# Order of the three weight kinds in the transpose and evacuation stages of the ternary-weight pipeline, with its PSUM hand-over at loop entry

A Trainium2 kernel in raw Bass, reviewed for correctness before it was run.

## The reference

~~~python
import numpy as np
import jax
import jax.numpy as jnp
def _softmax(x, axis=-1):
    return jax.nn.softmax(x, axis=axis)
def _gelu(x):
    return jax.nn.gelu(x, approximate=True)
def _silu(x):
    return jax.nn.silu(x)
def _sigmoid(x):
    return jax.nn.sigmoid(x)
def _layernorm(x, axis=-1, eps=1e-05):
    m = jnp.mean(x, axis=axis, keepdims=True)
    v = jnp.var(x, axis=axis, keepdims=True)
    return (x - m) / jnp.sqrt(v + eps)
def _scatter_add(tgt, idx, src, axis=0):
    return tgt.at[idx].add(src)
def _segment_sum(src, seg, n):
    return jax.ops.segment_sum(src, seg, n)
kernel_name = 'mk_adaln_ffn_d2_seqx_r4_d31ccf'
def setup_inputs(seed: int=0):
    np.random.seed(seed)
    _w = jnp.asarray
    def _rec_inputs():
        import jax
        import jax.numpy as jnp
        _rk = jax.random.key(seed)
        x = -7.109e-05 + 0.9999 * jax.random.normal(jax.random.fold_in(_rk, 1), (32, 64, 1024), jnp.float32)
        _lenS = 64 - jax.random.randint(jax.random.fold_in(_rk, 7), (32,), 0, max(1, 64 // 4) + 1, jnp.int32)
        _lenS2 = 64 - jax.random.randint(jax.random.fold_in(_rk, 8), (32,), 0, max(1, 64 // 4) + 1, jnp.int32)
        itok_B_0_15 = jax.random.randint(jax.random.fold_in(_rk, 11), (32,), 0, 16, jnp.int32)
        itok_B_3_7 = jax.random.randint(jax.random.fold_in(_rk, 12), (32,), 3, 8, jnp.int32)
        return (x, itok_B_0_15, itok_B_3_7)
    x, itok_B_0_15, itok_B_3_7 = _rec_inputs()
    def _L0_cond_setup():
        import jax, jax.numpy as jnp
        import numpy as np
        NUM_CONDITIONS = 16
        IN_CH = 64
        OUT_CH = 64
        B = 64
        T = 1024
        key = jax.random.key(seed)
        k_x, k_w, k_c = jax.random.split(key, 3)
        x = jax.random.normal(k_x, (B, IN_CH, T), dtype=jnp.float32)
        bound = float(np.sqrt(6.0 / IN_CH))
        weights = jax.random.uniform(k_w, (NUM_CONDITIONS, IN_CH, OUT_CH), dtype=jnp.float32, minval=-bound, maxval=bound)
        condition = jax.random.randint(k_c, (B,), 0, NUM_CONDITIONS, dtype=jnp.int64)
        return {'x': x, 'weights': weights, 'condition': condition}
    _L0_cond_all = _L0_cond_setup()
    _L0_cond_in = {k: v for k, v in _L0_cond_all.items() if k in ('weights',)}
    del _L0_cond_all
    def _L0_ffn_setup():
        import jax, jax.numpy as jnp
        import numpy as np
        B, S, IN, OUT = (4, 512, 1024, 1024)
        E, K, R = (8, 2, 16)
        CAP_FACTOR = 3.0
        ALPHA = 1.0 / R
        LN_EPS = 1e-05
        key = jax.random.key(seed)
        ks = jax.random.split(key, 6)
        return {'x': jax.random.normal(ks[0], (B, S, IN), dtype=jnp.float32), 'weight': jax.random.normal(ks[1], (OUT, IN), dtype=jnp.float32) * 0.02, 'lora_A': jax.random.normal(ks[2], (E, IN, R), dtype=jnp.float32) / np.sqrt(R), 'lora_B': jax.random.normal(ks[3], (E, R, OUT), dtype=jnp.float32) * 0.02, 'gw1': jax.random.normal(ks[4], (4 * E, IN), dtype=jnp.float32) * 0.02, 'gb1': jnp.zeros((4 * E,), dtype=jnp.float32), 'ln_gamma': jnp.ones((4 * E,), dtype=jnp.float32), 'ln_beta': jnp.zeros((4 * E,), dtype=jnp.float32), 'gw2': jax.random.normal(ks[5], (E, 4 * E), dtype=jnp.float32) * 0.02, 'gb2': jnp.zeros((E,), dtype=jnp.float32)}
    _L0_ffn_all = _L0_ffn_setup()
    _L0_ffn_in = {k: v for k, v in _L0_ffn_all.items() if k in ('weight', 'lora_A', 'lora_B', 'gw1', 'gb1', 'ln_gamma', 'ln_beta', 'gw2', 'gb2')}
    del _L0_ffn_all
    def _L1_cond_setup():
        import jax, jax.numpy as jnp
        import numpy as np
        MAX_LORAS, OUT, IN = (8, 1024, 1024)
        B, S = (4, 512)
        key = jax.random.key(seed)
        k1, k2, k3 = jax.random.split(key, 3)
        x = jax.random.normal(k1, (B, S, IN), dtype=jnp.float32)
        weight = jax.random.normal(k2, (MAX_LORAS, OUT, IN), dtype=jnp.float32) * 0.02
        adapter_ids = jax.random.randint(k3, (B,), 0, MAX_LORAS, dtype=jnp.int32)
        return {'x': x, 'weight': weight, 'adapter_ids': adapter_ids}
    _L1_cond_all = _L1_cond_setup()
    _L1_cond_in = {k: v for k, v in _L1_cond_all.items() if k in ('weight',)}
    del _L1_cond_all
    def _L1_ffn_setup():
        import jax, jax.numpy as jnp
        import numpy as np
        EPS = 1e-05
        def _bitlinear(x, w):
            scale = jnp.mean(jnp.abs(w))
            q = jnp.round(jnp.clip(w / (scale + EPS), -1.0, 1.0))
            deq = q * scale
            return x @ deq.T
        key = jax.random.key(seed)
        k1, k2, k3, k4 = jax.random.split(key, 4)
        B, S, H, I = (4, 512, 1024, 2752)
        return {'hidden_states': jax.random.normal(k1, (B, S, H), dtype=jnp.float32), 'w_gate': jax.random.normal(k2, (I, H), dtype=jnp.float32) * 0.02, 'w_up': jax.random.normal(k3, (I, H), dtype=jnp.float32) * 0.02, 'w_down': jax.random.normal(k4, (H, I), dtype=jnp.float32) * 0.02}
    _L1_ffn_all = _L1_ffn_setup()
    _L1_ffn_in = {k: v for k, v in _L1_ffn_all.items() if k in ('w_gate', 'w_up', 'w_down')}
    del _L1_ffn_all
    return {'x': x, 'itok_B_0_15': itok_B_0_15, 'itok_B_3_7': itok_B_3_7, 'L0_cond_weights': _L0_cond_in['weights'], 'L0_ffn_weight': _L0_ffn_in['weight'], 'L0_ffn_lora_A': _L0_ffn_in['lora_A'], 'L0_ffn_lora_B': _L0_ffn_in['lora_B'], 'L0_ffn_gw1': _L0_ffn_in['gw1'], 'L0_ffn_gb1': _L0_ffn_in['gb1'], 'L0_ffn_ln_gamma': _L0_ffn_in['ln_gamma'], 'L0_ffn_ln_beta': _L0_ffn_in['ln_beta'], 'L0_ffn_gw2': _L0_ffn_in['gw2'], 'L0_ffn_gb2': _L0_ffn_in['gb2'], 'L1_cond_weight': _L1_cond_in['weight'], 'L1_ffn_w_gate': _L1_ffn_in['w_gate'], 'L1_ffn_w_up': _L1_ffn_in['w_up'], 'L1_ffn_w_down': _L1_ffn_in['w_down']}
def reference(x, itok_B_0_15, itok_B_3_7, L0_cond_weights, L0_ffn_weight, L0_ffn_lora_A, L0_ffn_lora_B, L0_ffn_gw1, L0_ffn_gb1, L0_ffn_ln_gamma, L0_ffn_ln_beta, L0_ffn_gw2, L0_ffn_gb2, L1_cond_weight, L1_ffn_w_gate, L1_ffn_w_up, L1_ffn_w_down):
    import jax
    import jax.numpy as jnp
    def _L0_cond_ref(x, weights, condition):
        import jax, jax.numpy as jnp
        import numpy as np
        NUM_CONDITIONS = 16
        IN_CH = 64
        OUT_CH = 64
        B = 64
        T = 1024
        W = weights[condition]
        return jnp.einsum('bct,bcd->bdt', x, W)
    def _L0_ffn_ref(x, weight, lora_A, lora_B, gw1, gb1, ln_gamma, ln_beta, gw2, gb2):
        import jax, jax.numpy as jnp
        import numpy as np
        B, S, IN, OUT = (4, 512, 1024, 1024)
        E, K, R = (8, 2, 16)
        CAP_FACTOR = 3.0
        ALPHA = 1.0 / R
        LN_EPS = 1e-05
        orig_shape = x.shape
        xf = x.reshape(-1, orig_shape[-1])
        N = xf.shape[0]
        capacity = int(CAP_FACTOR * N / E)
        h = xf @ gw1.T + gb1
        mu = jnp.mean(h, axis=-1, keepdims=True)
        var = jnp.mean((h - mu) ** 2, axis=-1, keepdims=True)
        h = (h - mu) * jax.lax.rsqrt(var + LN_EPS) * ln_gamma + ln_beta
        h = jax.nn.relu(h)
        gates = h @ gw2.T + gb2
        top_v, top_i = jax.lax.top_k(gates, K)
        top_g = jax.nn.softmax(top_v, axis=-1)
        onehot = (top_i[..., None] == jnp.arange(E)).astype(xf.dtype)
        counts = onehot.sum(axis=0)
        allowed = (counts <= capacity).astype(xf.dtype)
        w = jnp.einsum('nke,nk,ke->ne', onehot, top_g, allowed)
        main = xf @ weight.T
        tmp = jnp.einsum('ni,eir->enr', xf, lora_A)
        tmp = tmp * w.T[:, :, None]
        lora = jnp.einsum('enr,ero->no', tmp, lora_B) * ALPHA
        out = main + lora
        return out.reshape(*orig_shape[:-1], weight.shape[0])
    def _L1_cond_ref(x, weight, adapter_ids):
        import jax, jax.numpy as jnp
        import numpy as np
        MAX_LORAS, OUT, IN = (8, 1024, 1024)
        B, S = (4, 512)
        w = weight[adapter_ids]
        return jnp.einsum('bsi,boi->bso', x, w)
    def _L1_ffn_ref(hidden_states, w_gate, w_up, w_down):
        import jax, jax.numpy as jnp
        import numpy as np
        EPS = 1e-05
        def _bitlinear(x, w):
            scale = jnp.mean(jnp.abs(w))
            q = jnp.round(jnp.clip(w / (scale + EPS), -1.0, 1.0))
            deq = q * scale
            return x @ deq.T
        gate = _bitlinear(hidden_states, w_gate)
        up = _bitlinear(hidden_states, w_up)
        inter = gate * up
        out = _bitlinear(inter, w_down)
        return out
    x = x + _L0_ffn_ref(_L0_cond_ref(x, L0_cond_weights, itok_B_0_15), L0_ffn_weight, L0_ffn_lora_A, L0_ffn_lora_B, L0_ffn_gw1, L0_ffn_gb1, L0_ffn_ln_gamma, L0_ffn_ln_beta, L0_ffn_gw2, L0_ffn_gb2)
    x = x + _L1_ffn_ref(_L1_cond_ref(x, L1_cond_weight, itok_B_3_7), L1_ffn_w_gate, L1_ffn_w_up, L1_ffn_w_down)
    return x
_drawn_inputs = setup_inputs
def setup_inputs(seed=0):
    import zlib
    import numpy as np
    out = dict(_drawn_inputs(seed))
    spreads = {'L0_ffn_gb1': (0.0, 0.8),
     'L0_ffn_ln_gamma': (1.0, 0.6),
     'L0_ffn_ln_beta': (0.0, 0.8),
     'L0_ffn_gb2': (0.0, 0.318)}
    factors = {'L0_ffn_lora_A': 3.082, 'L0_ffn_lora_B': 3.096, 'L0_ffn_gw1': 3.433, 'L0_ffn_gw2': 3.559}
    for name, (base, spread) in spreads.items():
        noise = np.random.default_rng([zlib.crc32(name.encode()), seed]).standard_normal(out[name].shape)
        drawn = base * np.exp(spread * noise) if base else spread * noise
        out[name] = jnp.asarray(drawn.astype(out[name].dtype))
    for name, factor in factors.items():
        out[name] = (out[name] * factor).astype(out[name].dtype)
    return out
~~~

## The kernel before

This version passed the check below.

Parts that the change does not touch are left out, as marked.

~~~python
from contextlib import ExitStack
import concourse.bass as bass
from concourse import mybir
F32 = mybir.dt.float32
F16 = mybir.dt.float16
I8 = mybir.dt.int8
I32 = mybir.dt.int32
U8 = mybir.dt.uint8
I16 = mybir.dt.int16
ALU = mybir.AluOpType
ACT = mybir.ActivationFunctionType
X = mybir.AxisListType.X
ds = bass.ds
P = 128
NB, SEQ, D = 32, 64, 1024
NTOK = NB * SEQ
NT = NTOK // P
KC = D // P
H = D // 2
E, R, GH = 8, 16, 32
ER = E * R
CAPACITY = 3 * NTOK // E
NADP = 8
NSLOT = (NB + NADP) // 2
INNER = 2752
IC = (INNER + P - 1) // P
LAST = INNER - (IC - 1) * P
GRP = 512
HALF = GRP // 2
NP = IC // 2
NG = NTOK // GRP
TPG = GRP // P
READ_DUMMY, WRITE_DUMMY, SECOND_DUMMY = NB, NB + 2, NB + 3
ACT_COLS = (NB + 4) * SEQ
ACT_SCALE = 2.0 ** 4
WGT_SCALE = 2.0 ** 10
PROD = ACT_SCALE * WGT_SCALE
INTER_SCALE = 2.0 ** 4
ROUND = 1.5 * 2.0 ** 23 + 15360.0
BITS = 15360.0
LN_EPS = 1e-5
Q_EPS = 1e-5
NPIECE_G = 16
PIECE_G = INNER * D // P // NPIECE_G
NPIECE = 24
PIECE = -(-2 * INNER * D // P // NPIECE)
F_PERM, F_COND, F_READ, F_WRITE, F_SECOND, F_RANK, F_ADP, F_CUM, F_USED = 0, 32, 64, 84, 104, 124, 144, 152, 160
NFIELD = 161
NXR = 6
NX1 = 3
NSG = 3
NSD = 6
QT = NT // 4
MIXES = {0: (0, 1), 1: (2,), 2: (3,), 3: (4,), 4: (5,), 5: (6, 7), 6: (8,), 7: (9,), 8: (10,), 9: (11, 12), 10: (13,),
         11: (14,), 12: (15,)}
GATES = {1: (0, 1), 2: (2,), 3: (3,), 4: (4,), 5: (5, 6), 6: (7,), 7: (8,), 8: (9,), 9: (10, 11), 10: (12,), 11: (13,),
         12: (14,), 13: (15,)}
QUARTER_AT = {4: 0, 7: 1, 10: 2, 13: 3}
SUMS_AT = {**{m: (m - 1,) for m in range(1, 11)}, 11: (10, 11, 12), 12: (13, 14, 15)}
LAST_TURN = 12
CHUNK_AT = 9
PIECES_AT = {0: range(4, 8), 1: range(8, 10), 3: range(10, 16), 6: range(16, 22), 9: range(22, 24)}
TURNS = {**{k: (k + 1,) for k in range(4)}, 4: (5, 6), 5: (7,), 6: (8,), 7: (9,), 8: (10, 11), 9: (12,), 10: (13,),
         11: (14,), 12: (15,)}
LORAS = {**{k: (k + 2,) for k in range(3)}, 3: (5, 6), 4: (7,), 5: (8,), 6: (9,), 7: (10, 11), 8: (12,), 9: (13,),
         10: (14,), 11: (15,), 12: ()}
GATE_STEPS = ((1, 0, 0, True), (3, 3, 2, True), (4, 4, 1, True), (5, 5, 3, True),
              (2, 1, 0, False), (6, 2, 2, False), (0, 6, 3, False))
STEPS = ((1, 0, 0, True), (3, 3, 2, True), (4, 4, 1, True), (5, 5, 3, True),
         (0, 1, 0, False), (6, 2, 2, False), (2, 6, 3, False))
def build_program(nc, x, adapter_id, cond_id, cond_w, w0, lora_a, lora_b, gw1, gb1, ln_g, ln_b, gw2, gb2,
                  w1, w_gate, w_up, w_down, out):
    ctx = ExitStack()
    with ctx:
        def sb(name, shape, dt):
            return ctx.enter_context(nc.sbuf_tensor(name, shape, dt))
        def sem(name):
            return ctx.enter_context(nc.semaphore(name))
        w1s_dram = nc.dram_tensor("w1s_scratch", [NADP, KC, P, 2 * D], F16, kind="Internal").ap()
        x1_dram = nc.dram_tensor("x1_scratch", [NTOK, D], F32, kind="Internal").ap()
        wa_dram = nc.dram_tensor("wa_scratch", [NP, P, 2, 7 * H], F16, kind="Internal").ap()
        wb_dram = nc.dram_tensor("wb_scratch", [7, P, NP, H], F16, kind="Internal").ap()
# ... lines 83 to 176 left out
        pair = [ctx.enter_context(nc.psum_tensor(f"pair{i}", [P, D], F32)) for i in range(4)]
# ... lines 178 to 251 left out
        q_turned = [sem(f"q_turned{i}") for i in range(3)]
        q_out = [sem(f"q_out{i}") for i in range(3)]
        wa_step = sem("wa_step")
        wa_ready = sem("wa_ready")
# ... lines 256 to 308 left out
        wd_view = w_down.rearrange("(t p) i -> p t i", p=P)
        def load_q(eng, p, h, n, last=False, kinds=range(3)):
            rows, cols = ((IC - 1) * P, LAST) if last else ((p + h * NP) * P, P)
            for kind in kinds:
                if not isinstance(p, int) or n >= 2:
                    eng.wait_ge(q_turned[kind], n - 1)
# ... lines 315 to 346 left out
        FIRST = 5
        INDEX_ALL = 7
        FIRST_OPTIONAL = NSLOT - 3
# ... lines 350 to 553 left out
        def _(pe):
# ... lines 555 to 620 left out
            def main(t, quarters=range(4)):
                acc = pair[2 + t % 2]
                for q in quarters:
                    if q == 0:
                        pe.wait_ge(y_low, t + 1)
                        wait_if(pe, acc_released, t - 1)
                        if t < 2:
                            pe.wait_ge(w0_low, KC)
                    for k in (2 * q, 2 * q + 1):
                        for a, b in ((0, 0), (0, 1), (1, 0)):
                            for h in range(2):
                                mm = pe.matmul(acc[:, h * H:(h + 1) * H], act_t[:, a, k, t * P:(t + 1) * P],
                                               w0_t[:, 4 * h:4 * h + 4, b, k, :],
                                               start=(k == 0 and a + b == 0), stop=(k == KC - 1 and a == 1))
                    if q == 3:
                        mm.then_inc(main_done, 1)
            def lora_pair(t):
                return pair[t if t < 2 else 3]
            def lora(t):
                if t == 0:
                    pe.wait_ge(tmpw_low, 2)
                elif t == 2:
                    pe.wait_ge(acc_released, NT)
                elif t > 2:
                    pe.wait_ge(x1_ready, t)
                for a, b in ((0, 0), (0, 1), (1, 0)):
                    for h in range(2):
                        mm = pe.matmul(lora_pair(t)[:, h * H:(h + 1) * H], tmpw_t[:, a, t * P:(t + 1) * P],
                                       lb[:, b, h * H:(h + 1) * H], start=(a + b == 0), stop=(a == 1))
                mm.then_inc(lora_done, 1)
            def turn_x1(t):
                pe.wait_ge(x1_ready, t + 1)
                if t == 0:
                    pe.wait_ge(acc_released, NT - 1)
                else:
                    pe.wait_ge(x1_low, t)
                transpose8(pair[2], x1_nat[t % NX1], ident).then_inc(x1_transposed, 1)
            for m in range(NT - 1):
                mixes, gates = MIXES.get(m, ()), GATES.get(m, ())
                for t in mixes[:1]:
                    mix(t)
                for t in gates[:1]:
                    gate(t)
                for t in mixes[1:]:
                    mix(t)
                for t in gates[1:]:
                    gate(t)
                main(m)
                if m == NT - 3:
                    pe.wait_ge(count_ready, 1)
                    pe.wait_ge(tmp_copied, NT)
                    pe.matmul(pair[1][:, 0:2 * E], ones[:, :], cnt[:, :, :].rearrange("p a b -> p (a b)"),
                              start=True, stop=True).then_inc(totals_done, 1)
            pe.wait_ge(tmpw_ready, 1)
            pe.wait_ge(y_low, NT)
            for t in range(NT):
                mm = pe.transpose(pair[t // 8][:, (t % 8) * P:(t % 8 + 1) * P], tmp[:, t, 0:ER], ident[:, :])
                if t % 8 == 7:
                    mm.then_inc(tmpw_transposed, 1)
            main(NT - 1, (0, 1, 2))
            lora(0)
            main(NT - 1, (3,))
            turn_x1(0)
            lora(1)
            def linear(k, s, turn_at={}, lora_at={}):
                rank = field(pe, F_RANK, k, NADP - 1)
                at = field(pe, F_READ, k, NB * SEQ)
                if k == 0:
                    pe.wait_ge(acc_released, NT)
                if k < 2:
                    pe.wait_ge(x1_ready, k + 1)
                pe.wait_ge(x1_low, min(k + 1, NT))
                pe.wait_ge(w1_loaded, rank * 32 + 32)
                wait_if(pe, z_copied_a, k - 1)
                wait_if(pe, z_copied_v, k - 1)
                buf = (rank + 1) % 2
                n = 0
                for c in range(KC):
                    if c in turn_at:
                        wait_if(pe, z_low, k - 1)
                        turn_x1(turn_at[c])
                    if c in lora_at:
                        lora(lora_at[c])
                    for a, b in ((0, 0), (0, 1), (1, 0)):
                        for h in range(2):
                            mm = pe.matmul(pair[s][:, h * H:(h + 1) * H], act_t[:, a, c, ds(at, P)],
                                           w1_t[:, ds(buf, 1), b, c, h * H:(h + 1) * H].rearrange("p x o -> p (x o)"),
                                           start=(n == 0), stop=(n == 3 * KC - 1))
                        n += 1
                mm.then_inc(z_done, 1)
            def linear_t(k, s):
                pe.wait_ge(z_copied_a, k + 1)
                pe.wait_ge(z_copied_v, k + 1)
                pe.wait_ge(x1_low, max(TURNS[min(k + 1, LAST_TURN)]) + 1)
                wait_if(pe, z_low, k)
                transpose8(pair[2], z_nat[s], ident).then_inc(z_transposed, 1)
            pe.wait_ge(consts_ready, 9)
            for k in range(LAST_TURN + 1):
                turns, loras = TURNS[k], LORAS[k]
                linear(k, k % 2, {4: turns[0]} if len(turns) == 1 else {3: turns[0], 6: turns[1]},
                       {6: loras[0]} if len(loras) == 2 else {})
                if loras:
                    lora(loras[-1])
                if k > 0:
                    linear_t(k - 1, (k - 1) % 2)
            def halves(a):
                return a.bitcast(F16).rearrange("p (k c two) -> p k c two", k=KC, two=2)[:, :, :, 0]
            def turn_q(n, h, p, kinds=(2, 0, 1)):
                for kind in kinds:
                    pe.wait_ge(*((rounded[kind], n + 1) if kind else ((rounded[0], rounded_odd)[h], p + 1)))
                    if isinstance(n, int) and n < 3 and kind == 2:
                        pe.wait_ge(q_out[0], n + 1)
                    elif isinstance(n, int) and 0 < n <= 3 and kind == 0:
                        pe.wait_ge(q_out[2], n)
                    elif not isinstance(n, int) or n > 0:
                        pe.wait_ge(q_out[kind], n)
                    src = halves((wq_gate[h], wq_up[h], wq_down[h])[kind])
                    dst = q_bank(n, kind)
                    for k in range(KC):
                        mm = pe.transpose(dst[:, k * P:(k + 1) * P], src[:, k], ident16[:, :])
                    mm.then_inc(q_turned[kind], 1)
            def gate_up(n, s):
                pe.wait_ge(q_out[0], n + 1)
                pe.wait_ge(q_out[1], n + 1)
                wait_if(pe, prod_done, n - 1)
                if isinstance(n, int) and n == 0:
                    pe.wait_ge(z_copied_a, FIRST_OPTIONAL - 1)
                    pe.wait_ge(z_copied_v, FIRST_OPTIONAL - 1)
                if isinstance(n, int) and n == 1:
                    pe.wait_ge(gate_scaled, 1)
                for dst, first in ((gate_bank(n, s), 2), (pair[1][:, s * H:(s + 1) * H], 0)):
                    for k in range(KC):
                        for a in range(2):
                            mm = pe.matmul(dst,
                                           wa[s][:, first + k // 4, (k % 4) * P:(k % 4 + 1) * P],
                                           act_t[:, a, k, 0:GRP],
                                           start=(k == 0 and a == 0), stop=(k == KC - 1 and a == 1))
                mm.then_inc(gu_done, 1)
            k = FIRST_OPTIONAL
            pe.wait_ge(stat_summed, 3)
            pe.wait_ge(x1_ready, NT)
            pe.matmul(pair[3][:, 0:3], ones[:, :], ssum[:, 0:3], start=True, stop=True).then_inc(totals_done, 1)
            linear(k - 4, 1)
            linear_t(k - 5, 0)
            turn_q(0, 0, 0, (0, 1))
            linear(k - 3, 0)
            turn_q(0, 0, 0, (2,))
            linear_t(k - 4, 1)
            linear(k - 2, 1)
            turn_q(1, 1, 0, (0, 1))
            linear_t(k - 3, 0)
            linear(k - 1, 0)
            turn_q(1, 1, 0, (2,))
            linear_t(k - 2, 1)
            turn_q(2, 0, 1, (0, 1))
            pe.wait_ge(z_low, GRP // SEQ)
            gate_up(0, 0)
            linear_t(k - 1, 0)
            gate_up(1, 1)
            pe.wait_ge(z_low, k)
            pairs = field(pe, F_CUM, NADP - 1, NSLOT)
            with pe.If(pairs > k):
                pe.wait_ge(prod_done, 2)
                linear(k, (k) % 2)
                linear_t(k, (k) % 2)
                pe.wait_ge(z_low, k + 1)
                with pe.If(pairs > k + 1):
                    linear(k + 1, (k + 1) % 2)
                    linear_t(k + 1, (k + 1) % 2)
                    pe.wait_ge(z_low, k + 1 + 1)
                    with pe.If(pairs > k + 2):
                        linear(k + 2, (k + 2) % 2)
                        linear_t(k + 2, (k + 2) % 2)
                        pe.wait_ge(z_low, k + 2 + 1)
            def token_op(g, o, k):
                if o < 3:
                    at_g, quarter = g, (0, 2, 3)[o]
                else:
                    at_g, quarter = g - 1, o - 3
                c = at_g * GRP + quarter % 2 * HALF
                return [act_t[:, a, quarter // 2 * 4 + k, c:c + HALF] for a in range(2)]
            def unit(g, i, s):
                base = NP * (g - 1) + 2 * i + s
                s_bank = (s + g) % 2
                pe.wait_ge(step_loaded[s], 16 * i + 16 * (9 * g - 5 + s))
                if isinstance(i, int) and i == 0:
                    pe.wait_ge(t_low, 4 * g)
                    pe.wait_ge(out21_done, 2 * g - 1 + s)
                else:
                    pe.wait_ge(inter1_done, base - 1)
                for j in range(7):
                    o_a, o_b, b, opens = GATE_STEPS[j]
                    if j == 4:
                        pe.wait_ge(p1_copied, base + 1)
                    if j == 5:
                        pe.wait_ge(c22_step, 2 * base + 1)
                    if j == 6:
                        pe.wait_ge(c22_step, 2 * base + 2)
                    for h in (1, 0):
                        for k in range(KC // 2):
                            moving = token_op(g, o_b, k)
                            for a in range(2):
                                mm = pe.matmul(bank(s_bank, b)[:, (1 - h) * HALF:(2 - h) * HALF],
                                               ring_a[s][:, h, o_a, k], moving[a],
                                               start=(opens and h == 1 and k == 0 and a == 0),
                                               stop=((not opens or b == 1) and h == 0 and k == KC // 2 - 1
                                                     and a == 1),
                                               skip_group_check=True)
                    mm.then_inc(gs_done if j < 6 else step_done, 1)
            def down(g):
                for j in range(7):
                    o_a, o_b, b, opens = STEPS[j]
                    q = 18 * g + j
                    r = (q + 1) % 2
                    if j == 1:
                        pe.wait_ge(half_loaded, 16 * (g + 1))
                    else:
                        pe.wait_ge(step_loaded[r], 16 * (q // 2 + 1))
                    cut = (NP - 1, FIRST, NP)[min(j, 2)]
                    for part in (range(0, cut), range(cut, NP))[:2 if cut < NP else 1]:
                        if j == 1 and part[0] > 0:
                            pe.wait_ge(step_loaded[r], 16 * (q // 2 + 1))
                        for tp in range(2):
                            s_bank = (NP + g + tp) % 2
                            if j == 0 and part[0] == 0 and tp == 0:
                                pe.wait_ge(inter_low, NP * g + NP - 1)
                                if g == 0:
                                    for kind in range(3):
                                        pe.wait_ge(q_out[kind], IC)
                            if j == 0 and part[0] == 0 and tp == 1:
                                if g == 0:
                                    pe.wait_ge(prod_done, IC)
                                else:
                                    pe.wait_ge(inter1_done, NP * g)
                            if j == 0 and part[0] > 0 and tp == 0:
                                pe.wait_ge(inter_low, NP * g + NP)
                            if j == 4:
                                pe.wait_ge(dp1_copied, 2 * g + tp + 1)
                            if j == 5:
                                pe.wait_ge(du5_done, 2 * g + tp + 1)
                            if j == 6:
                                pe.wait_ge(out22_done, 2 * g + tp + 1)
                            for p in part:
                                for a in range(2):
                                    mm = pe.matmul(bank(s_bank, b), iop[:, a, p, o_a, tp * P:(tp + 1) * P],
                                                   ring_b[r][:, p], start=(opens and p == 0 and a == 0),
                                                   stop=(not opens or b == 1) and p == NP - 1 and a == 1,
                                                   skip_group_check=True)
                            if part[-1] == NP - 1:
                                mm.then_inc(dn_done if tp == 0 else step_done, 1)
            turn_q(2, 0, 1, (2,))
            with loop(pe, 1, NP - 1) as i:
                turn_q(2 * i + 1, 1, i)
                gate_up(2 * i, 0)
                turn_q(2 * i + 2, 0, i + 1)
                gate_up(2 * i + 1, 1)
            turn_q(IC - 1, 1, NP - 1)
            gate_up(IC - 2, 0)
            gate_up(IC - 1, 1)
            down(0)
            for g in range(1, NG):
                unit(g, 0, 0)
                unit(g, 0, 1)
                with loop(pe, 1, NP // 2) as i:
                    unit(g, i, 0)
                    unit(g, i, 1)
                unit(g, NP // 2, 0)
                down(g)
        @block.scalar
        def _(act):
            def high(dst, src, scale):
                return act.activation(dst, src, ACT.Copy, scale=scale)
            ps8 = [p[:, :].rearrange("p (k c) -> p k c", k=KC) for p in pair]
            def high_w0(r):
                act.wait_ge(w0_transposed, r + 1)
                high(w0_t[:, r, 0], ps8[W0_PAIR[r % 4]], WGT_SCALE).then_inc(w0_high, 1)
            def y_part(t):
                act.wait_ge(y_done, t + 1)
                high(act_t[:, 0, :, t * P:(t + 1) * P], chunked(mix_pair(t)), ACT_SCALE).then_inc(y_high, 1)
            def tmp_part(t):
                s = t % 2
                act.wait_ge(tmp_done, t + 1)
                high(tmp[:, t, :], pair[1][:, s * H:s * H + ER + GH], 1.0 / PROD).then_inc(tmp_copied, 1)
            def w_part(j, q):
                act.wait_ge(w_loaded[q], 16 * j + 16)
                wait_if(act, w_stored[q], 16 * j)
                high(w_split[q][:, 0], w_nat[q], WGT_SCALE).then_inc(w_high, 1)
            def store_w(j, q):
                act.wait_ge(w_low, 4 * j + q + 1)
                act.dma_start(w1s_rows[4 * j + q], w_split[q].rearrange("p s i -> p (s i)")).then_inc(w_stored[q], 16)
            def w_step(j):
                for q in range(4):
                    w_part(j, q)
                    if q > 0:
                        store_w(j, q - 1)
                store_w(j, 3)
            def sum_gate(p):
                s = p % NSG
                act.wait_ge(gate_loaded[s], 16 * (p // NSG + 1))
                act.activation(stat_gate[s], stat_gate[s], ACT.Abs, accum_out=stat_g[:, p:p + 1]).then_inc(gate_summed, 1)
            def gate_root(j):
                own = slice(j * QT, (j + 1) * QT)
                act.wait_ge(var_ready, j + 1)
                act.activation(row[:, 2, own], row[:, 1, own], ACT.Sqrt).then_inc(gate_std, 1)
            act.wait_ge(ids_loaded, 48)
            for r in range(1, KC, 2):
                act.dma_start(w0_nat[r], w0[r * P:(r + 1) * P, :]).then_inc(w0_loaded[r], 16)
                if r == 1:
                    act.dma_start(gw1_nat[0:GH, :], gw1).then_inc(gw1_loaded, 16)
            act.dma_start(lora_b_nat, lora_b.rearrange("e r o -> (e r) o")).then_inc(lora_loaded, 16)
            high_w0(0)
            high_w0(1)
            act.wait_ge(gw1_transposed, 1)
            high(ag[:, 0, :, ER:ER + GH], pair[2][:, 0:KC * GH].rearrange("p (k c) -> p k c", k=KC),
                 WGT_SCALE).then_inc(ag_high, 1)
            for r in range(2, KC):
                high_w0(r)
            for t in range(2):
                y_part(t)
            act.wait_ge(lora_loaded, 16 * (KC + 1))
            high(ag[:, 0, :, 0:ER], lora_a_nat.rearrange("p k e r -> p k (e r)"), WGT_SCALE).then_inc(ag_high, 1)
            high(lb[:, 0, :], lora_b_nat, WGT_SCALE).then_inc(ag_high, 1)
            used = field(act, F_USED, 0, NADP)
            for m in range(1, NT + 1):
                mixes, gates = MIXES.get(m, ()), GATES.get(m, ())
                for t in mixes[:1]:
                    y_part(t)
                for t in gates[:1]:
                    tmp_part(t)
                for t in mixes[1:]:
                    y_part(t)
                for t in gates[1:]:
                    tmp_part(t)
                if m == NT - 3:
                    gate_root(3)
                    act.wait_ge(var_ready, 5)
                    act.activation(row[:, 5, :], row[:, 4, :], ACT.Exp).then_inc(gate_std, 1)
                j = m - 1
                if j < 2:
                    w_step(j)
                else:
                    with act.If(used > j // 2):
                        w_step(j)
                if m - 1 in QUARTER_AT and m - 1 != NT - 3:
                    gate_root(QUARTER_AT[m - 1])
                for p in SUMS_AT.get(m, ()):
                    sum_gate(p)
            def sum_up(p):
                at_p, n = piece_cols(p)
                act.wait_ge(piece_loaded[piece_slot(p)], piece_count(p))
                act.activation(stat_in[piece_slot(p)][:, 0:n], stat_in[piece_slot(p)][:, 0:n], ACT.Abs,
                               accum_out=stat_u[:, p // 2:p // 2 + 1]).then_inc(up_summed, 1)
            for p in (0, 2):
                sum_up(p)
            for i in range(2):
                act.wait_ge(tmpw_transposed, i + 1)
                high(tmpw_t[:, 0, i * D:(i + 1) * D], pair[i][:, :], 1.0).then_inc(tmpw_high, 1)
            def store_x1(t):
                act.wait_ge(x1_ready, t + 1)
                act.dma_start(x1_dram[t * P:(t + 1) * P, :], x1_nat[t % NX1]).then_inc(x1_stored[t % NX1], 16)
            def x1_part(t):
                act.wait_ge(x1_transposed, t + 1)
                high(act_t[:, 0, :, t * P:(t + 1) * P], ps8[2], ACT_SCALE).then_inc(x1_high, 1)
            store_x1(0)
            x1_part(0)
            store_x1(1)
            def copy_z(k, s):
                act.wait_ge(z_done, k + 1)
                high(z_nat[s][:, 0:H], pair[s][:, 0:H], 1.0 / PROD).then_inc(z_copied_a, 1)
            def high_z(k):
                d0 = field(act, F_WRITE, k, WRITE_DUMMY * SEQ)
                d1 = field(act, F_SECOND, k, SECOND_DUMMY * SEQ)
                act.wait_ge(z_transposed, k + 1)
                high(act_t[:, 0, :, ds(d0, SEQ)], ps8[2][:, :, 0:SEQ], ACT_SCALE)
                high(act_t[:, 0, :, ds(d1, SEQ)], ps8[2][:, :, SEQ:P], ACT_SCALE).then_inc(z_high, 1)
            for k in range(LAST_TURN + 1):
                for p in PIECES_AT.get(k, ())[::2]:
                    sum_up(p)
                for t in TURNS[k]:
                    x1_part(t)
                for t in LORAS[k][:-1]:
                    store_x1(t)
                copy_z(k, k % 2)
                for t in LORAS[k][-1:]:
                    store_x1(t)
                if k > 0:
                    high_z(k - 1)
                if k == 6:
                    for p in range(22, NPIECE):
                        load_piece(act, p)
                if k == CHUNK_AT:
                    act.wait_ge(up_summed, NPIECE // 2)
                    act.wait_ge(down_summed, NPIECE // 2)
                    load_q(act, 0, 0, 0)
                    load_q(act, 0, 1, 1, kinds=(0, 1))
            act.wait_ge(x1_ready, NT)
            load_q(act, 0, 1, 1, kinds=(2,))
            def round_q(n, h, p):
                for kind in (1, 2):
                    act.wait_ge(clipped[kind], n + 1)
                    tile = (wq_gate[h], wq_up[h], wq_down[h])[kind]
                    act.activation(tile, tile, ACT.Copy, bias=ROUND, scale=inv[:, kind:kind + 1])\
                       .then_inc(rounded[kind], 1)
            def store_q(n, h, p, kinds=(2, 0, 1)):
                for kind in kinds:
                    act.wait_ge(q_turned[kind], n + 1)
                    src = q_bank(n, kind).bitcast(I16).rearrange("p (a b) -> p a b", a=2)
                    if kind == 0 and (not isinstance(n, int) or n >= 2):
                        act.wait_ge(gu_done, n - 1)
                        act.wait_ge(wa_stored[h], 16 * p)
                    if kind == 2 and h == 0:
                        wait_if(act, wb_stored, 16 * p)
                    if kind < 2:
                        dst = wa[h][:, 2 - 2 * kind:4 - 2 * kind]
                    else:
                        dst = wd[:, 0:8:7] if h == 0 else wd[:, 1:3]
                    act.activation(dst, src, ACT.Copy, bias=-BITS).then_inc(q_out[kind], 1)
            def scale_gate(n, s):
                act.wait_ge(gu_done, n + 1)
                wait_if(act, prod_done, n - 1)
                act.activation(gate_s[s], gate_bank(n, s), ACT.Copy, scale=inter_c[:, 0:1]).then_inc(gate_scaled, 1)
            def high_inter(g, u, s):
                act.wait_ge(st_ready, g * NP + u + 1)
                act.activation(at(iop[:, 0], u), st[s][:, 0:7], ACT.Copy).then_inc(inter_high, 1)
            def copy_p1(g, u, s):
                base = NP * (g - 1) + u
                act.wait_ge(gs_done, 6 * base + 1)
                wait_if(act, u2_done, base)
                act.activation(p1_s, bank((s + g) % 2, 0), ACT.Copy).then_inc(p1_copied, 1)
            def down(g):
                for tp in range(2):
                    if tp == 0:
                        act.wait_ge(dn_done, 7 * g + 1)
                    else:
                        act.wait_ge(step_done, 18 * g + 1)
                    if g == 0 and tp == 0:
                        for h in range(2):
                            act.wait_ge(wa_stored[h], 16 * NP)
                    if g > 0:
                        act.wait_ge(inter1_done, NP * g)
                    act.activation(dp1[tp], bank((NP + g + tp) % 2, 0), ACT.Copy).then_inc(dp1_copied, 1)
            def high_t(g, k):
                act.wait_ge(t_ready, 4 * g + k + 1)
                act.activation(act_t[:, 0, k::4, g * GRP:(g + 1) * GRP],
                               t32[:, :, :].rearrange("p (q a) c -> p q (a c)", q=2), ACT.Copy).then_inc(t_high, 1)
            k = FIRST_OPTIONAL
            act.wait_ge(scales_ready, 1)
            round_q(0, 0, 0)
            copy_z(k - 4, 1)
            high_z(k - 5)
            for s in range(NX1):
                act.wait_ge(x1_stored[s], x1_stores(s))
            store_q(0, 0, 0, (0, 1))
            round_q(1, 1, 0)
            copy_z(k - 3, 0)
            store_q(0, 0, 0, (2,))
            high_z(k - 4)
            copy_z(k - 2, 1)
            store_q(1, 1, 0, (0, 1))
            high_z(k - 3)
            round_q(2, 0, 1)
            copy_z(k - 1, 0)
            store_q(1, 1, 0, (2,))
            high_z(k - 2)
            scale_gate(0, 0)
            store_q(2, 0, 1, (0, 1))
            high_z(k - 1)
            round_q(3, 1, 1)
            scale_gate(1, 1)
            pairs = field(act, F_CUM, NADP - 1, NSLOT)
            with act.If(pairs > k):
                copy_z(k, (k) % 2)
                high_z(k)
                with act.If(pairs > k + 1):
                    copy_z(k + 1, (k + 1) % 2)
                    high_z(k + 1)
                    with act.If(pairs > k + 2):
                        copy_z(k + 2, (k + 2) % 2)
                        high_z(k + 2)
            for m in range(2, 5):
                if m > 2:
                    scale_gate(m - 1, (m - 1) % 2)
                if m == 2:
                    store_q(2, 0, 1, (2,))
                store_q(m + 1, (m + 1) % 2, (m + 1) // 2)
                round_q(m + 2, m % 2, m // 2 + 1)
                if m % 2 == 0:
                    high_inter(0, m // 2 - 1, (m // 2 - 1) % 2)
            with act.Fori(1, 4) as i:
                for c in range(1, 5):
                    m = 4 * i + c
                    scale_gate(m - 1, (c - 1) % 2)
                    store_q(m + 1, (c + 1) % 2, 2 * i + (c + 1) // 2)
                    round_q(m + 2, c % 2, 2 * i + c // 2 + 1)
                    if c % 2 == 0:
                        high_inter(0, 2 * i + c // 2 - 1, (c // 2 - 1) % 2)
            for m in range(17, IC + 1):
                scale_gate(m - 1, (m - 1) % 2)
                if m < IC - 1:
                    store_q(m + 1, (m + 1) % 2, (m + 1) // 2)
                if m < IC - 2:
                    round_q(m + 2, m % 2, m // 2 + 1)
                if m % 2 == 0:
                    high_inter(0, m // 2 - 1, (m // 2 - 1) % 2)
            for g in range(NG):
                if g > 0:
                    copy_p1(g, 0, 0)
                    with act.Fori(0, NP // 2) as i:
                        copy_p1(g, 2 * i + 1, 1)
                        high_inter(g, 2 * i, 0)
                        copy_p1(g, 2 * i + 2, 0)
# ... lines 1132 to 1140 left out
        def _(v):
# ... lines 1142 to 1414 left out
            def turn_b(p):
                v.wait_ge(q_out[2], 2 * p + 2)
                v.tensor_tensor(wd[:, 3], wd[:, 7], wd[:, 0], ALU.subtract).then_inc(wb_step, 1)
                v.tensor_tensor(wd[:, 5], wd[:, 2], wd[:, 7], ALU.subtract).then_inc(wb_step, 1)
# ... lines 1419 to 1425 left out
            def turn_a(n, h):
                t = wa[h]
                v.wait_ge(q_out[0], n + 1)
                v.wait_ge(q_out[1], n + 1)
                v.tensor_tensor(t[:, 4], t[:, 0], t[:, 1], ALU.add).then_inc(wa_step, 1)
                v.tensor_tensor(t[:, 6], t[:, 2], t[:, 0], ALU.subtract).then_inc(wa_step, 1)
# ... lines 1432 to 1631 left out
_INS = ['x', 'itok_B_3_7', 'itok_B_0_15', 'L0_cond_weights', 'L0_ffn_weight', 'L0_ffn_lora_A', 'L0_ffn_lora_B',
        'L0_ffn_gw1', 'L0_ffn_gb1', 'L0_ffn_ln_gamma', 'L0_ffn_ln_beta', 'L0_ffn_gw2', 'L0_ffn_gb2',
        'L1_cond_weight', 'L1_ffn_w_gate', 'L1_ffn_w_up', 'L1_ffn_w_down']
def kernel(**inputs):
# ... lines 1636 to 1641 left out
    for name in _INS:
        a = _np.ascontiguousarray(inputs[name])
        arrays[f"in_{name}"] = a
        args.append(nc.dram_tensor(f"in_{name}", a.shape, _mybir.dt.from_np(a.dtype), kind="ExternalInput").ap())
    args.append(nc.dram_tensor("out", (NB, SEQ, D), F32, kind="ExternalOutput").ap())
# ... lines 1647 to 1650 left out
~~~

## The change

The steady state of the layer-1 quantisation pipeline should serve gate and up weights before down weights. `gate_up` needs only kinds 0 and 1, so the change transposes them first on the tensor engine and evacuates them first on the scalar engine. Both default orders move from (2, 0, 1) to (0, 1, 2). One wait on `q_out[2]` ahead of the loop covers the bank that kinds 0 and 2 share for the first three chunks.

~~~diff
--- before.py
+++ after.py
@@ -724,9 +724,9 @@
                 if k > 0:
                     linear_t(k - 1, (k - 1) % 2)
             def halves(a):
                 return a.bitcast(F16).rearrange("p (k c two) -> p k c two", k=KC, two=2)[:, :, :, 0]
-            def turn_q(n, h, p, kinds=(2, 0, 1)):
+            def turn_q(n, h, p, kinds=(0, 1, 2)):
                 for kind in kinds:
                     pe.wait_ge(*((rounded[kind], n + 1) if kind else ((rounded[0], rounded_odd)[h], p + 1)))
                     if isinstance(n, int) and n < 3 and kind == 2:
                         pe.wait_ge(q_out[0], n + 1)
@@ -868,8 +868,9 @@
                                                    skip_group_check=True)
                             if part[-1] == NP - 1:
                                 mm.then_inc(dn_done if tp == 0 else step_done, 1)
             turn_q(2, 0, 1, (2,))
+            pe.wait_ge(q_out[2], 3)
             with loop(pe, 1, NP - 1) as i:
                 turn_q(2 * i + 1, 1, i)
                 gate_up(2 * i, 0)
                 turn_q(2 * i + 2, 0, i + 1)
@@ -1020,9 +1021,9 @@
                     act.wait_ge(clipped[kind], n + 1)
                     tile = (wq_gate[h], wq_up[h], wq_down[h])[kind]
                     act.activation(tile, tile, ACT.Copy, bias=ROUND, scale=inv[:, kind:kind + 1])\
                        .then_inc(rounded[kind], 1)
-            def store_q(n, h, p, kinds=(2, 0, 1)):
+            def store_q(n, h, p, kinds=(0, 1, 2)):
                 for kind in kinds:
                     act.wait_ge(q_turned[kind], n + 1)
                     src = q_bank(n, kind).bitcast(I16).rearrange("p (a b) -> p a b", a=2)
                     if kind == 0 and (not isinstance(n, int) or n >= 2):
~~~

## The check

The check is the build for the chip, then a run in the instruction-level simulator with its race detector on. The run must end, and the outputs must be finite and agree with the reference within bounds. The ways it can end:

A. it passes
B. a data race: two accesses to the same memory (SBUF, PSUM or DRAM) that nothing orders, a PSUM bank conflict among them
C. a semaphore race: a wait that different increments can meet, or an increment or clear that is not ordered with a wait and can change what the wait sees
D. deadlock or hang: instructions wait on each other for ever, whether the build finds the cycle, the simulator stops, or the run times out
E. NaN or inf turns up in an output or on the way
F. wrong values: finite, but they differ from the reference by more than the check allows
G. a read of memory that was never written or still holds another tile's data, or an access out of bounds
H. the build refuses the kernel: no space, an operand or instruction that the hardware rules do not allow, or a check of the builder such as low-precision accumulation
I. the chip stops the program with an error

## The review, before the run

**Shared PSUM bank at loop entry (highest risk).** `q_bank` is not shown, but the waits in `turn_q` reveal its layout. For integer `n < 3`, kind 2 waits `q_out[0] >= n + 1`. For `0 < n <= 3`, kind 0 waits `q_out[2] >= n`. So kinds 0 and 2 share one bank for n = 0, 1, 2, and kind 2 has its own bank from n = 3.

The loop index is not a Python int, so trip i = 1 (n = 3) takes the last branch, `pe.wait_ge(q_out[kind], n)`. Kind 0 then waits only for `q_out[0] >= 3`. That does not cover the scalar engine's read of chunk 2, kind 2, in the same bank. The old order was safe because kind 2 came first and waited `q_out[2] >= 3`. The new `pe.wait_ge(q_out[2], 3)` replaces exactly that. The third increment comes from `store_q(2, 0, 1, (2,))`, the last read of the shared bank. From n = 4, kind 0 follows only itself there.

**Can the added wait hang?** The scalar engine reaches `store_q(2, 0, 1, (2,))` at m = 2, after `scale_gate(1, 1)` and the optional slots. It needs three things:
- `q_turned[2] >= 3`, from the `turn_q(2, 0, 1, (2,))` just before the wait.
- `wb_stored >= 16`, which goes back to `turn_b(0)` and `q_out[2] >= 2`.
- No loop instruction of the tensor engine.

The old first loop instructions already waited for the same value.

**Evacuation order.** Kind 0 carries the guards on `wa[h]`: `gu_done >= n - 1` and `wa_stored[h] >= 16 * p`. Kind 1 relies on them by program order, and 0 still precedes 1. Kind 2 writes only `wd`. For h = 0 it keeps its own `wb_stored` wait, and h = 1 follows in order. Kinds 0 and 1 took nothing from kind 2's waits except the bank case above.

**New dependency chains.** `q_out[2]` for chunk n now comes after kind 0's rounding of n and after the `wa` store of chunk n-2.
- `turn_b(p)` waits `q_out[2] >= 2 * p + 2`, chunk 2p+1. A cycle would arise if the vector engine ran `turn_b(p)` before `turn_a(2p-1)`, or before rounding chunk 2p+1.
- The scalar schedule at step m is store m+1, round m+2, so roundings run a chunk ahead. `turn_a(2p-1)` belongs about two steps earlier.
- The vector and store-queue schedules are not shown, so this is inference. It is the least trusted place.
- `load_q` waits on kinds in the order 0, 1, 2, which agrees with the new order.

**Matmul and evacuation cycle.** The tensor engine runs turn n, then `gate_up(n-1)`. `store_q(n)` needs `gate_up(n-2)`, which precedes turn n. For n = 3, `gu_done >= 2` is met by `gate_up(1, 1)` before the loop. No cycle.

**Counts.** NP = 11 and IC = 22. The loop runs i = 1..9, so n = 3..20, and `turn_q(IC - 1, 1, NP - 1)` adds 21. With the three prologue chunks every `q_turned` and `q_out` reaches 22, which `down(0)` waits for on all three kinds. The permutation adds no increment.

**Code that used the last kind as a proxy.** Kind 1 used to finish last; now kind 2 does. The visible consumers name their kinds: `gate_up` and `turn_a` wait 0 and 1, `turn_b` waits 2, `load_q` waits per kind. A hidden buffer reuse might lean on `q_turned[1]` alone. The ring load for `down(0)` should need all down weights stored, which implies kind 2 is done.

**Prologue.** Every early call passes `kinds` explicitly, so its order is unchanged.

**Bank conflicts.** The Trainium skill's PSUM page says two engines must not touch one bank and quadrant together. Per-kind `q_out` waits precede every rewrite of a bank, and `q_turned` precedes every read.

**Numerics, shapes, initialisation.** Same instructions, operands and dtypes; only their order changes.

Chances: A 84%, B 5%, C 1%, D 6%, E 0.5%, F 2%, G 1%, H 0.3%, I 0.2%.
Forecast: A

## The result

The version passed the check. It also gave the right result on a Trainium2 chip.

## An earlier try

An earlier version of this change failed with a data race:

~~~text
PsumBankConflict: PSUM bank conflict (core 0): Activation READ(pair3) and the earlier PE WRITE(pair3) both use PSUM bank 6, partitions 0-31, and nothing orders them: the earlier instruction is PE instruction #2704 and engine Activation is only synchronized with PE instructions through #2696. Two engines may not access one 2048-byte PSUM bank within the same 32-partition quadrant at the same time, reads included and whether or not their bytes overlap (here partitions 0-127 on PE and 0-127 on Activation): the bank is one single-ported RAM per partition and the hardware does not arbitrate. On trn2 the NEFF runs to completion and NRT reports TRAINIUM_NC_ERROR_TYPE_PSUM_COLLISION (NRT_EXEC_COMPLETED_WITH_ERR, code 1004), a colliding read can return corrupted data and a colliding Activation or DVE write is mostly dropped; measured for every pairing of a PE write, an Activation read or write and a DVE read or write in one block, clean across quadrants and across banks. Order the two with a semaphore wait, or put them on different banks. (neuron-cc's scheduler fences such pairs, in a pass concourse does not run; Tile serializes the accesses to each PSUM bank.)
[cut]
~~~

From that version to this one:

~~~diff
--- before.py
+++ after.py
@@ -863,18 +863,19 @@
                             for p in part:
                                 for a in range(2):
                                     mm = pe.matmul(bank(s_bank, b), iop[:, a, p, o_a, tp * P:(tp + 1) * P],
                                                    ring_b[r][:, p], start=(opens and p == 0 and a == 0),
                                                    stop=(not opens or b == 1) and p == NP - 1 and a == 1,
                                                    skip_group_check=True)
                             if part[-1] == NP - 1:
                                 mm.then_inc(dn_done if tp == 0 else step_done, 1)
             turn_q(2, 0, 1, (2,))
+            pe.wait_ge(q_out[2], 3)
             with loop(pe, 1, NP - 1) as i:
                 turn_q(2 * i + 1, 1, i)
                 gate_up(2 * i, 0)
                 turn_q(2 * i + 2, 0, i + 1)
                 gate_up(2 * i + 1, 1)
             turn_q(IC - 1, 1, NP - 1)
             gate_up(IC - 2, 0)
             gate_up(IC - 1, 1)
             down(0)
~~~

## Which parts matter

Each of these was run through the same check:

- the change without its part at lines 728 to 728 (from `def turn_q(n, h, p, kinds=(2, 0, 1)):`) of the kernel before: passed the check
- the change without its part at lines 872 to 872 (from `with loop(pe, 1, NP - 1) as i:`) of the kernel before: failed with a data race ("PsumBankConflict: PSUM bank conflict (core 0): Activation READ(pair3) and the earlier PE WRITE(pair3) both use PSUM bank 6, partitions 0-31, and nothing orders them: the earlier instruction is PE instruction #2704 and engine Activation is only synchronized with PE instructions through #2696. Two engines may not access one 2048-byte PSUM bank within the same 32-partition quadrant at the same time, reads included and whether or not their bytes overlap (here partitions 0-127 on PE and 0-127 on Activation): the bank is one single-ported RAM per partition and")
- the change without its part at lines 1024 to 1024 (from `def store_q(n, h, p, kinds=(2, 0, 1)):`) of the kernel before: passed the check

## Why

**The hand-over at loop entry.** Kind 0 of chunk 3 is the loop's first rewrite of the bank that kinds 0 and 2 shared for chunks 0 to 2, and the reordered `turn_q` puts it ahead of kind 2's own wait for `q_out[2]` to reach 3. The loop index is not a Python int, so that call takes the last branch, `pe.wait_ge(q_out[kind], n)`. It therefore waits for `q_out[0]` to reach 3. That says nothing about the scalar engine's read of chunk 2, kind 2. The branch `0 < n <= 3`, which would wait on `q_out[2]`, is not reached for n = 3.

`pe.wait_ge(q_out[2], 3)` closes this. The first three increments of `q_out[2]` come from kind 2 of chunks 0, 1 and 2, and the third is attached to the last read of the shared bank.

The runs decide it. The earlier try, without this line, failed with "Activation READ(pair3) and the earlier PE WRITE(pair3) both use PSUM bank 6". Leaving the line out of the present version gives the same message. Counting two banks per `pair`, bank 6 is the first half of `pair3`. Eight transposes of 128 two-byte columns fill 2048 bytes, one bank.

**Which order needs the wait.** With the old `turn_q` order and the wait kept, the check passes. There kind 2 comes first and itself waits for `q_out[2]` to reach 3, so the line repeats an existing wait. With the old `store_q` order and the new `turn_q` order it also passes. These two orders need not match, because in the loop, past its first trip's hand-over, the bank waits are per kind. The scalar engine waits on `q_turned[kind]`, and from n = 4 the tensor engine waits on `q_out[kind]` of the previous chunk.

**The added wait cannot hang.** In tensor order it follows `turn_q(2, 0, 1, (2,))` and precedes the loop. The scalar engine's third increment is in `store_q(2, 0, 1, (2,))` at m = 2. That call needs that transpose and the `wb_stored` guard, and no visible loop instruction. What raises `wb_stored` is in lines left out, but the old loop's first transpose already stood behind the same wait, and that version passed. A threshold of 2 would be met by chunk 1 and would leave the race open (not run). A threshold of 4 would hang (not run): the tensor wait stands before the loop, the fourth increment comes from `store_q` of chunk 3, and that call needs a transpose inside the loop.

**SBUF targets in `store_q`.** Only kind 0 carries `act.wait_ge(gu_done, n - 1)` and `act.wait_ge(wa_stored[h], 16 * p)`. Kind 1 writes the same `wa[h]` under those waits by program order, and 0 precedes 1 in both orders. An order with 1 before 0 would drop that cover (not run). Kind 2 writes `wd` under its own `wb_stored` wait for h = 0, and h = 1 follows it in chunk order.

**Consumers.** `gate_up` and `turn_a` wait for kinds 0 and 1, `turn_b` for kind 2, and `down(0)` for all three at IC. No visible reader takes the last kind as a proxy for the others. The counts stay at 3 + 18 + 1 = 22 per kind.

**Not settled.** `q_bank`, `gate_bank` and most of the vector engine's schedule are in lines left out. That they hold no cycle under the new order rests on the pass. Whether the new order is faster is not shown by any run.

## On a chip

This version also gave the right result on a Trainium2 chip, so little stays open for it. By the skill's page on the PSUM, the hardware does not arbitrate a bank shared by two engines: a collision raises an error, with the run completing under status 1004, and can corrupt a read, near the edge of the overlap even without the error. How the variant without the wait behaves on a chip is not run.

## The review in hindsight

The forecast was right, and the step that decided it was sound. The review read the bank layout out of the wait branches, saw that "trip i = 1 (n = 3) takes the last branch", and concluded that kind 0 then waits only for `q_out[0] >= 3`. It named the scalar read of chunk 2, kind 2, as uncovered, and matched the new wait to that read. The earlier try and the run without the line agree with this: their message names the two engines and a bank of `pair3`, though not the chunk or the kind.

It also showed that the wait is reachable by tracing `store_q(2, 0, 1, (2,))` back to the transpose just before it, so the new line could not be waiting on the loop it guards.

The place it trusted least, the vector engine's order of `turn_a` and `turn_b`, held. It was marked as inference, which was fair for lines left out.

One thing could have been added: the two reorderings are separable, and by the code only the one in `turn_q` creates the need for the wait. The runs with a part left out show that either reordering passes without the other when the wait is kept; neither was run alone without the wait.

## What to carry to other kernels

When the order of work inside a stage changes, look for buffers whose sharing differs between the prologue and the steady loop, and recheck the first loop trip. A wait that covered the hand-over may have done so only because its item came first. Check which branch a guard such as `isinstance(n, int)` takes when the index becomes a loop register: a condition written for n = 3 does not help if n = 3 is reached inside the loop. At a PSUM hand-over, check that some wait orders the rewrite after the last reader of that bank, with the threshold counted out.
